# A change to a kernel

A Trainium2 kernel in raw Bass. Each change is traced through the code before it is run; then its result is given, and at the end why.

## The inputs

From the reference program:

~~~python
kernel_name = 'mk_vit_tower_d1_tok_img768_r4_5db87c'
~~~

The reference program's inputs, by name, type and shape:

~~~text
x: float32 [4, 3, 112, 112]
L0_tok_w: float32 [192, 3, 8, 8]
L0_tok_b: float32 [192]
L0_attn_qkv_w: float32 [576, 192]
L0_attn_qkv_b: float32 [576]
L0_attn_out_w: float32 [192, 192]
L0_attn_out_b: float32 [192]
L0_ffn_Wr: float32 [16, 192]
L0_ffn_W1: float32 [16, 192, 768]
L0_ffn_b1: float32 [16, 768]
L0_ffn_W2: float32 [16, 768, 192]
L0_ffn_b2: float32 [16, 192]
~~~

## The kernel

This version passes the check below. Parts that the changes do not touch are left out, as marked.

~~~python
from contextlib import ExitStack
import concourse.bass as bass
from concourse import mybir
F32 = mybir.dt.float32
BF16 = mybir.dt.bfloat16
U32 = mybir.dt.uint32
I32 = mybir.dt.int32
ALU = mybir.AluOpType
ACT = mybir.ActivationFunctionType
AX = mybir.AxisListType.X
P = 128
IMG = 4
TP = 98
NQ = 2 * TP
NT = 2 * IMG
TOK = NT * TP
D = 192
KC = 96
H, HD = 12, 16
G6 = 6
QK = ("query", "key")
PARTS = 3
STACK = (((0, 1, 0), (1, 1, 0), (2, 1, 0), (3, 1, 1), (4, 1, 1), (5, 1, 2)),
         ((0, 3, 0), (3, 2, 0), (5, 1, 0)))
LOW = 32
NE, FF = 16, 768
FC = FF // P
CAP = P
NOV = 12
ROW = D + 2
RING = 8
EOG = 4
LAST = NE - 1
W2R = FC * D + FC
XS_LOADS = ((0, 1), (1, 4), (4, 10), (10, 16))
AWAKE = {("A1", 0): 2, ("A3", 0): 4, ("A1", 1): 2, ("A3", 1): 8,
         ("D1", 3): 2, ("D2", 3): 3, ("D3", 3): 22, ("E1", 3): 3, ("E2", 3): 12}
AWAKE_MAXIMA = (1, 0, 0, 0)
AWAKE_TOKENS = 16
AWAKE_COUNTS = 26
WARM_SCALES = 2
GROUP = 4
PROBS = 2 * GROUP
MAGIC = 12582912.0
BIG = 65536.0
LARGE = 1e30
EPS = 1e-5
PADS_TOKENS, PADS = 2, 12
C_ID, C_MAGIC, C_REV, C_E128, C_THR, C_TRI16, C_OVC, C_I12, C_LT = 0, 128, 140, 156, 172, 178, 434, 450, 462
C_N = C_LT + TP
def schedule():
    order = [(kind, b, 0) for b in range(2) for kind in ("A1", "A2q", "A2k", "A3")]
    for b in range(-1, IMG + 1):
# ... lines 54 to 59 left out
        elif b < IMG:
            beside = {0: [("E1", b - 2)], 2: [("E2", b - 2)], 3: [("G", b - 2)], 4: [("D1", b - 1)],
                      5: [("E3", b - 2), ("D2", b - 1)], 6: [("D3", b - 1), ("L", b - 1)],
                      8: [("E1", b - 1)], 9: [("E2", b - 1), ("G", b - 1)], 11: [("E3", b - 1)]}
        else:
            beside = {0: [("D1", b - 1), ("D2", b - 1), ("D3", b - 1), ("L", b - 1), ("E1", b - 1)]}
        if b == 0:
# ... lines 67 to 75 left out
    order += [("E2", IMG - 1, 0), ("G", IMG - 1, 0), ("E3", IMG - 1, 0)]
    return order
def vit_block(nc, xp, wtok, tokb, wqkv, qkb, vb, wout, outb, wr, w1, w2, b2, consts, out):
    order = schedule()
# ... lines 80 to 86 left out
    with ExitStack() as ctx:
        def sb(name, shape, dt=F32):
            return ctx.enter_context(nc.sbuf_tensor(name, shape, dt))
        def sem(name):
            return ctx.enter_context(nc.semaphore(name))
        ps = ctx.enter_context(nc.psum_tensor("ps", [P, 8, 512], F32))
        halves_out = nc.dram_tensor("halves_out", (2 * TOK + (EOG + 1) * CAP, D), F32, kind="Internal").ap()
        slots = nc.dram_tensor("slots", ((NE + NOV) * CAP, ROW), F32, kind="Internal").ap()
        parts_out = nc.dram_tensor("parts_out", (IMG, 2, 2, PARTS * KC, NQ), BF16, kind="Internal").ap()
# ... lines 96 to 143 left out
        lexp, top_sel, others, second_sel = (
            sb(n, [TP, 2, NE]) for n in ("lexp", "top_sel", "others", "second_sel"))
        oh = sb("oh", [TP, 2, NT, NE])
        maskb = sb("maskb", [TP, 2, NE], BF16)
        acc = sb("acc", [TP, IMG + 1, NE], BF16)
        rkv = sb("rkv", [TP, NT, NE])
        big = sb("big", [TP, 2, NE])
        sel = sb("sel", [TP, 2, 2, NE])
        slotf = sb("slotf", [TP, IMG, 2, 2])
        slotu = sb("slotu", [TP, IMG, 2, 2], U32)
        tokid = sb("tokid", [TP, 2, NT], U32)
        padrow = sb("padrow", [P, EOG + 1, ROW])
        ring1 = sb("ring1", [KC, RING, 2 * FF])
        ring2 = sb("ring2", [P, RING, W2R])
        ringb = sb("ringb", [P, RING, D])
        taken = [0]
        def view(width):
            taken[0] += width
            return room[:, taken[0] - width:taken[0]]
        xs = view(NE * ROW).rearrange("p (e c) -> p e c", e=NE)
        xsT = view(4 * CAP)[0:KC, :].rearrange("p (b k n) -> p b k n", b=2, k=2)
        hT = view(FC * CAP).rearrange("p (m n) -> p m n", m=FC)
        eo = view(2 * D).rearrange("p (b d) -> p b d", b=2)
        eog = view((EOG + 1) * D).rearrange("p (b d) -> p b d", b=EOG + 1)
        token_no = qk_room[:, :]
        one_hot, last_id = parts_room[:, 0:TOK], parts_room[:, TOK:TOK + 2]
        split_in = [x_sb[0:TP, 0:NT * D].rearrange("p (t d) -> p t d", t=NT), h]
        extra_cmp = view(NE * NE)[0:TP, :]
        extra_e = view(3 * NE)[0:TP, :].rearrange("p (i e) -> p i e", i=3)
        extra_val = view(2 * NT * NE)[0:TP, :].rearrange("p (i t e) -> p i t e", i=2, t=NT)
        extra_sel = view(2 * NT * NE)[0:TP, :].rearrange("p (k t e) -> p k t e", k=2, t=NT)
        extra_slotf = view(2 * NT)[0:TP, :].rearrange("p (k t) -> p k t", k=2)
        extra_slot = view(2 * NT)[0:TP, :].bitcast(U32).rearrange("p (k t) -> p k t", k=2)
        extra_idf = view(NOV + 1)[0:1, :]
        extra_id = view(NOV + 1)[0:1, :].bitcast(I32)
        ident = con[:, C_ID:C_ID + P]
        con_in, x_in, wt_in, small_in, row_in, pad_in = (sem(n) for n in
            ("con_in", "x_in", "wt_in", "small_in", "row_in", "pad_in"))
        ring_in = [sem(f"ring_in{i}") for i in range(RING)]
        scales_ready, clipped, weights_quantised = sem("scales_ready"), sem("clipped"), sem("weights_quantised")
        dve_link, pool_link = sem("dve_link"), sem("pool_link")
        pool_set = sem("pool_set")
        padded = sem("padded")
        amax_ready, amax_turned, scale_diag, scale_spread, quantised = (sem(n) for n in
            ("amax_ready", "amax_turned", "scale_diag", "scale_spread", "quantised"))
        tok_done, h_ready, xn1_ready = sem("tok_done"), sem("h_ready"), sem("xn1_ready")
        misc_ready = sem("misc_ready")
        bank_read = [sem(f"bank_read{i}") for i in range(2)]
        hb_ready, moments_ready, rstd_ready = sem("hb_ready"), sem("moments_ready"), sem("rstd_ready")
        whole_ready, parts_ready, parts_stored, stack_in = ([sem(f"{n}_{i}") for i in QK] for n in
            ("whole_ready", "parts_ready", "parts_stored", "stack_in"))
        mxp_ready, pick_ready = sem("mxp_ready"), sem("pick_ready")
        s_done, mx_ready = sem("s_done"), sem("mx_ready")
        st_done, exp_done, pv_done, oT_ready = (sem(n) for n in ("st_done", "exp_done", "pv_done", "oT_ready"))
        xn2_ready, lexp_ready, mask_ready, slot_ready, base_ready, rows_ready = (sem(n) for n in
            ("xn2_ready", "lexp_ready", "mask_ready", "slot_ready", "base_ready", "rows_ready"))
        halves_zeroed, scattered = sem("halves_zeroed"), sem("scattered")
        xs_in = [sem(f"xs_in{i}") for i in range(len(XS_LOADS))]
        t_done, xsT_ready, w1_done, gelu_done, w2_done, eo_ready, eog_ready = (sem(n) for n in
            ("t_done", "xsT_ready", "w1_done", "gelu_done", "w2_done", "eo_ready", "eog_ready"))
        added = [sem(f"added{i}") for i in range(EOG)]
        numbered, ids_known, chosen = sem("numbered"), sem("ids_known"), sem("chosen")
        halves_in = [sem(f"halves_in{c}") for c in range(IMG)]
        last_sum, picked, summed, out_ready, out_done = (sem(n) for n in
            ("last_sum", "picked", "summed", "out_ready", "out_done"))
        acc_ready, counted, counts_read, extra_known, extra_scattered = (sem(n) for n in
            ("acc_ready", "counted", "counts_read", "extra_known", "extra_scattered"))
        extra_seen, extras_out = sem("extra_seen"), sem("extras_out")
        second_known, second_ready, gates_ready = sem("second_known"), sem("second_ready"), sem("gates_ready")
        extra_in, extra_turned, extra_x, extra_w1, extra_gelu, extra_w2, extra_sum, extra_out, extra_added = (
            sem(n) for n in ("extra_in", "extra_turned", "extra_x", "extra_w1", "extra_gelu", "extra_w2",
                             "extra_sum", "extra_out", "extra_added"))
        def load_of(e):
            return next(i for i, (first, end) in enumerate(XS_LOADS) if first <= e < end)
        block = ctx.enter_context(nc.Block())
        def bank_of(kind, b, i=0):
            return 6 + piece[(kind, b, i)] % 2
        def bank_is_free(pe, kind, b, i=0):
            n = piece[(kind, b, i)]
            if n >= 2:
                pe.wait_ge(bank_read[n % 2], n // 2)
        def prob(n):
            return probs[n // GROUP % 2][:, n % GROUP]
        def computed(eng, kind, b, i=0):
            eng.wait_ge(misc_ready, piece[(kind, b, i)] + 1)
        def read_out(eng, kind, b, i=0):
            n = piece[(kind, b, i)]
            eng.wait_ge(bank_read[n % 2], n // 2 + 1)
        def freed_by(kind, b, i=0):
            return bank_read[piece[(kind, b, i)] % 2]
        def side(e):
            return (e + e // LAST) % 2
        def extra_tiles(eng):
            eng.wait_ge(extra_known, 1)
            return eng.value_load(extra_id[0:1, NOV:NOV + 1], min_val=0, max_val=NOV)
        def later_tiles(eng, n, tile):
            with eng.If(n > 1):
                with eng.Fori(1, NOV) as i:
                    with eng.If(i < n):
                        tile(i)
        @block.sync
        def _(sp):
# ... lines 246 to 250 left out
            def load_first(e):
                r = e % RING
                sp.dma_start(ring1[:, r, :], w1[e]).then_inc(ring_in[r], 16)
            def load_second(e):
                r = e % RING
                sp.dma_start(ring2[:, r, :], w2[e]).then_inc(ring_in[r], 16)
                sp.dma_start(ringb[:, r, :], b2[e:e + 1, :].to_broadcast([P, D])).then_inc(ring_in[r], 16)
            def restack(b):
                for i, name in enumerate(QK):
# ... lines 260 to 262 left out
                if b >= 3:
                    sp.wait_ge(st_done, H * (b - 2))
                for i, stack in ((0, qst), (1, kst)):
                    sp.wait_ge(parts_stored[i], 16 * (b + 1))
                    for row, many, part in STACK[i]:
                        sp.dma_start(stack[HD * row:HD * (row + many), b % 3, :, :]
                                     .rearrange("p (g h) n -> p g (h n)", g=2),
                                     parts_out[b, i, :, KC * part:KC * (part + many), :]
# ... lines 271 to 289 left out
            for e in range(RING, NE):
                sp.wait_ge(eo_ready, e - RING + 1)
                load_first(e)
                load_second(e)
            def load_extra(i):
                e = sp.value_load(extra_id[0:1, bass.ds(i, 1)], min_val=0, max_val=NE - 1)
                sp.dma_start(ring1[:, 0, :], w1[bass.ds(e, 1), :, :].rearrange("e p f -> (e p) f")
                             ).then_inc(extra_in, 16)
                sp.dma_start(ring2[:, 0, :], w2[bass.ds(e, 1), :, :].rearrange("e p f -> (e p) f")
                             ).then_inc(extra_in, 16)
                sp.dma_start(ringb[:, 0, :], b2[bass.ds(e, 1), :].to_broadcast([P, D])).then_inc(extra_in, 16)
                sp.dma_start(xs[:, 0, :], slots[bass.ds(i * CAP + NE * CAP, CAP), :]).then_inc(extra_in, 16)
            n = extra_tiles(sp)
            with sp.If(n > 0):
                sp.wait_ge(eo_ready, RING + 1)
                sp.wait_ge(added[0], 16)
                sp.wait_ge(extra_scattered, 16 * 2 * NT)
                load_extra(0)
            def extra_tile(i):
                sp.wait_ge(extra_added, 16 * i)
                load_extra(i)
            later_tiles(sp, n, extra_tile)
            for i in range(EOG):
                sp.wait_ge(added[i], 16 * len(range(i, LAST, EOG)))
            sp.wait_ge(extras_out, 1)
            sp.wait_ge(base_ready, IMG)
# ... lines 316 to 326 left out
        def image(ap, b):
            return ap.rearrange("p (k n) -> p k n", k=2)[:, :, NQ * b:NQ * (b + 1)]
        def first_guess(engine, tiles, link):
            some = slice(tiles[0], tiles[-1] + 1)
            var, y = nw[:, 0, some], rstd[:, some]
            link(engine.tensor_scalar(var, mv[:, some, 1], EPS, None, ALU.add))
            link(engine.tensor_scalar(y.bitcast(I32), var.bitcast(I32), -0.5, float(0x5F3759DF),
                                      ALU.mult, ALU.add))
            return var, y, nw[:, 1, some]
        def split(engine, i, link):
            engine.tensor_tensor(parts[:, i, :, 1, :], qk[:, i, :, :], parts[:, i, :, 0, :], ALU.subtract)
            link(engine.tensor_tensor(qk[:, i, :, :], qk[:, i, :, :], parts[:, i, :, 0, :], ALU.subtract))
            engine.tensor_tensor(parts[:, i, :, 2, :], qk[:, i, :, :], parts[:, i, :, 1, :],
                                 ALU.subtract).then_inc(parts_ready[i], 1)
        @block.gpsimd
        def _(pool):
# ... lines 343 to 372 left out
            def link(ins):
                pool_links[0] += 1
                ins.then_inc(pool_link, 1)
                pool.wait_ge(pool_link, pool_links[0])
            pool.wait_ge(row_in, 64)
            for kind, b, _ in order:
# ... lines 379 to 405 left out
                if kind == "E3":
# ... lines 407 to 416 left out
                    for i in range(2):
                        for k in range(2):
                            nc.gpsimd.indirect_dma_start(
                                slots, bass.IndirectOffsetOnAxis(slotu[:, b, k, i:i + 1], axis=0),
                                rows[k][:, 2 * b + i, :], None,
                                bounds_check=NE * CAP - 1, oob_is_err=False).then_inc(scattered, 16)
            pool.wait_ge(halves_zeroed, 16)
            for e in range(LAST):
# ... lines 425 to 430 left out
                if e < NT:
                    with pool.If(n > 0):
                        for k in range(2):
                            nc.gpsimd.indirect_dma_start(
                                slots, bass.IndirectOffsetOnAxis(extra_slot[:, k, e:e + 1], axis=0),
                                rows[k][:, e, :], None,
                                bounds_check=(NE + NOV) * CAP - 1, oob_is_err=False).then_inc(extra_scattered, 16)
                if e == NT:
                    nc.gpsimd.iota(token_no.bitcast(I32), pattern=[[1, TOK]], base=0,
                                   channel_multiplier=0).then_inc(numbered, 1)
            def extra_tile(i):
                pool.wait_ge(extra_out, i + 1)
                pool.sem_inc(extra_seen, 1)
                nc.gpsimd.indirect_dma_start(
                    halves_out, bass.IndirectOffsetOnAxis(xs[:, 0, ROW - 1:ROW].bitcast(U32), axis=0),
                    eog[:, EOG, :], None).then_inc(extra_added, 16)
                pool.wait_ge(extra_added, 16 * i + 16)
# ... lines 448 to 451 left out
        def bring_group(act, group):
            act.wait_ge(pv_done, group + 1)
            b = group // 3
            if b >= 2:
                computed(act, "D1", b - 2, 1)
            nc.scalar.copy(oT[:, b % 2, group % 3, :],
                           ps[:, 4 + group % 2, 0:NQ]).then_inc(oT_ready, 1)
        @block.scalar
        def _(act):
# ... lines 461 to 479 left out
            for kind, b, s in order:
# ... lines 481 to 517 left out
                        read_out(act, "E2", b - 1)
                    nc.scalar.copy(xn2T[0:KC, :, :], pb).then_inc(freed_by(kind, b), 1)
                if kind == "E2":
                    read_out(act, "E2", b)
                    nc.scalar.activation(lexp[:, :, :], lg[:, :, :], ACT.Exp).then_inc(lexp_ready, 1)
                if kind == "G":
                    act.wait_ge(second_known, b + 1)
                    nc.scalar.activation(second_exp[:, :], second[:, :], ACT.Exp).then_inc(second_ready, 1)
            nc.scalar.activation(warm[:, 1:2], padrow[:, 0, 0:1], ACT.Gelu)
            def extra_tile(i):
                for m in range(FC):
                    act.wait_ge(extra_w1, FC * i + m + 1)
                    nc.scalar.activation(hT[:, m, :], ps[:, m % 4, 0:CAP], ACT.Gelu,
                                         bias=ring2[:, 0, FC * D + m:FC * D + m + 1]).then_inc(extra_gelu, 1)
                act.wait_ge(extra_w2, i + 1)
                nc.scalar.copy(warm[0:1, 1:2], con[0:1, 0:1])
            for e in range(NE):
                if e == RING:
                    n = extra_tiles(act)
                if e == LAST:
                    with act.If(n > 0):
                        act.wait_ge(w2_done, LAST)
                        extra_tile(0)
                    later_tiles(act, n, extra_tile)
                act.wait_ge(ring_in[e % RING], 48 * (e // RING + 1))
                for m in range(FC):
                    act.wait_ge(w1_done, FC * e + m + 1)
                    if m == 0 and e:
                        act.wait_ge(w2_done, e)
                    nc.scalar.activation(hT[:, m, :],
                                         ps[:, (FC * e + m) % 4, 0:CAP],
                                         ACT.Gelu, bias=ring2[:, e % RING, FC * D + m:FC * D + m + 1]
                                         ).then_inc(gelu_done, 1)
        @block.vector
        def _(dve):
            links = [0]
            def link(ins):
                links[0] += 1
                ins.then_inc(dve_link, 1)
                dve.wait_ge(dve_link, links[0])
            V = nc.vector
            link(V.memset(ones[:, :], 1.0))
            link(V.memset(acc[:, 0, :], 0.0))
# ... lines 561 to 577 left out
            dve.wait_ge(scales_ready, 1)
            halves = wt_sb[:, :].rearrange("p (k n) -> p k n", k=2)
            V.tensor_scalar(halves, halves, sc[0:KC, 4:5], 127.0, ALU.mult, ALU.min).then_inc(dve_link, 1)
            links[0] += 1
            for b in range(IMG):
# ... lines 583 to 585 left out
                if b == 0:
                    dve.wait_ge(dve_link, links[0] - 1)
                    link(V.tensor_scalar(halves, halves, -127.0, MAGIC, ALU.max, ALU.add))
                    V.tensor_scalar(wtq[0:KC, :, :], halves, MAGIC, None, ALU.subtract).then_inc(weights_quantised, 1)
                else:
                    dve.wait_ge(dve_link, links[0])
                V.tensor_scalar(image(x_sb[0:KC, :], b), image(x_sb[0:KC, :], b), -127.0, MAGIC,
                                ALU.max, ALU.add).then_inc(clipped, 1)
            def embed(b):
                dve.wait_ge(tok_done, b + 1)
                V.scalar_tensor_tensor(h[:, 2 * b:2 * b + 2, :],
                                       ps[0:TP, b, 0:2 * D].rearrange("p (t d) -> p t d", t=2), sc[0:TP, 2:3],
                                       rowb[:, 0, :].unsqueeze(1).to_broadcast([TP, 2, D]),
                                       ALU.mult, ALU.add).then_inc(h_ready, 1)
            def moments(tiles, link_last):
                for t in tiles:
                    last = V.bn_stats(stats[:, t, :], h[:, t, :])
                link(last)
                for t in tiles:
                    last = V.bn_aggr(mv[:, t, :], stats[:, t, :])
                link_last(last)
            def inverse_root(tiles):
                var, y, t = first_guess(V, tiles, link)
                for _ in range(3):
                    link(V.tensor_tensor(t, y, y, ALU.mult))
                    link(V.scalar_tensor_tensor(t, t, -0.5, var, ALU.mult, ALU.mult))
                    link(V.scalar_tensor_tensor(y, t, 1.5, y, ALU.add, ALU.mult))
            def normalise(tiles, dst, done):
                for t in tiles:
                    V.tensor_scalar(dst[:, t, 0:D], h[:, t, :], mv[:, t, 0:1], rstd[:, t:t + 1],
                                    ALU.subtract, ALU.mult).then_inc(done, 1)
            def layernorm(tiles, dst, done):
                moments(tiles, link)
                inverse_root(tiles)
                normalise(tiles, dst, done)
            def over_experts(ap):
                return ap.unsqueeze(2).to_broadcast([TP, 2, NE])
            def constant(c):
                return con[0:TP, c:c + NE].unsqueeze(1).to_broadcast([TP, 2, NE])
# ... lines 625 to 653 left out
            def place(b):
                t2 = slice(2 * b, 2 * b + 2)
                ranks = ps[0:TP, bank_of("E3", b), 0:2 * NE].rearrange("p (t e) -> p t e", t=2)
                link(V.tensor_scalar(big[:, :, :], ranks, float(CAP), BIG, ALU.is_ge, ALU.mult))
                V.tensor_tensor(rkv[:, t2, :], ranks, constant(C_E128), ALU.add).then_inc(freed_by("E3", b), 1)
                read_out(dve, "E3", b)
                link(V.tensor_tensor(big[:, :, :], big[:, :, :], rkv[:, t2, :], ALU.add))
                for k in range(2):
                    last = V.tensor_tensor(sel[:, k, :, :], oh[:, k, t2, :], big[:, :, :], ALU.mult)
                link(last)
                link(V.tensor_reduce(slotf[:, b, :, :], sel[:, :, :, :], AX, ALU.add))
                V.tensor_copy(slotu[:, b, :, :], slotf[:, b, :, :]).then_inc(slot_ready, 1)
# ... lines 666 to 675 left out
            for kind, b, i in order:
# ... lines 677 to 717 left out
                if kind == "D3":
# ... lines 719 to 724 left out
                    if b < IMG - 2:
                        moments(range(2 * b, 2 * b + 2), lambda last: last.then_inc(moments_ready, 1))
                    else:
                        moments(range(2 * b, 2 * b + 2), link)
                        inverse_root(range(2 * b, 2 * b + 2))
# ... lines 730 to 732 left out
                    normalise(range(2 * b, 2 * b + 2), rows[0], xn2_ready)
                if kind == "E2":
                    computed(dve, kind, b)
                    choose(b)
                if kind == "E3":
                    computed(dve, kind, b)
                    place(b)
            def bring_tokens(e):
                dve.wait_ge(t_done, e + 1)
                if e >= 2:
                    dve.wait_ge(w1_done, FC * (e - 1 + e // LAST))
                V.tensor_copy(xsT[:, side(e), :, :],
                              ps[0:KC, 6 + side(e), 0:2 * CAP].rearrange("p (k n) -> p k n", k=2)
                              ).then_inc(xsT_ready, 1)
            dve.wait_ge(counted, 1)
            cmp6 = extra_cmp[:, 0:NE * 6].rearrange("p (e j) -> p e j", j=6)
            V.tensor_tensor(cmp6, ps[0:TP, 5, 0:NE].unsqueeze(2).to_broadcast([TP, NE, 6]),
                                con[0:TP, C_THR:C_THR + 6].unsqueeze(1).to_broadcast([TP, NE, 6]),
                                ALU.is_gt).then_inc(counts_read, 1)
            def find_extra():
                of, upto, start = (extra_e[:, i, :] for i in range(3))
                dve.wait_ge(counts_read, 1)
                link(V.tensor_reduce(of, cmp6, AX, ALU.add))
                square = extra_cmp.rearrange("p (e f) -> p e f", e=NE)
                link(V.tensor_tensor(square, of.unsqueeze(1).to_broadcast([TP, NE, NE]),
# ... lines 758 to 760 left out
                link(V.tensor_tensor(start, upto, of, ALU.subtract))
                link(V.scalar_tensor_tensor(start, start, float(CAP), con[0:TP, C_OVC:C_OVC + NE],
                                            ALU.mult, ALU.add))
                def all_tiles(ap):
                    return ap.unsqueeze(1).to_broadcast([TP, NT, NE])
                val, small = extra_val[:, 0, :, :], extra_val[:, 1, :, :]
                link(V.tensor_tensor(small, rkv[:, :, :], all_tiles(con[0:TP, C_E128:C_E128 + NE]), ALU.subtract))
                link(V.tensor_scalar(small, small, float(CAP), BIG, ALU.is_lt, ALU.mult))
                link(V.tensor_tensor(val, rkv[:, :, :], all_tiles(start), ALU.add))
                link(V.tensor_tensor(val, val, small, ALU.add))
# ... lines 771 to 774 left out
                link(V.tensor_copy(extra_slot, extra_slotf))
                table = extra_cmp[0:1, 0:NOV * NE].rearrange("p (i e) -> p i e", i=NOV)
                link(V.tensor_tensor(table, upto[0:1, :].unsqueeze(1).to_broadcast([1, NOV, NE]),
                                     con[0:1, C_I12:C_I12 + NOV].unsqueeze(2).to_broadcast([1, NOV, NE]),
                                     ALU.is_le))
                link(V.tensor_reduce(extra_idf[:, 0:NOV], table, AX, ALU.add))
                link(V.tensor_scalar(extra_idf[:, 0:NOV], extra_idf[:, 0:NOV], float(NE - 1), None, ALU.min))
                link(V.tensor_copy(extra_idf[:, NOV:NOV + 1], upto[0:1, NE - 1:NE]))
                V.tensor_copy(extra_id, extra_idf).then_inc(extra_known, 1)
            def bring_extra(i):
                dve.wait_ge(extra_turned, i + 1)
                V.tensor_copy(xsT[:, 1, :, :],
                              ps[0:KC, 7, 0:2 * CAP].rearrange("p (k n) -> p k n", k=2)).then_inc(extra_x, 1)
            def add_bias(e):
                dve.wait_ge(w2_done, e + 1)
                dve.wait_ge(ring_in[e % RING], 48 * (e // RING + 1))
                return V.tensor_tensor(eo[:, side(e), :], ps[:, 4 + side(e), 0:D], ringb[:, e % RING, :], ALU.add)
            def extra_tile(i):
                dve.wait_ge(extra_w2, i + 1)
                V.tensor_tensor(eo[:, 1, :], ps[:, 5, 0:D], ringb[:, 0, :], ALU.add).then_inc(extra_sum, 1)
                dve.wait_ge(extra_sum, i + 1)
                V.tensor_scalar(eog[:, EOG, :], eo[:, 1, :], xs[:, 0, D:D + 1], None,
                                ALU.mult).then_inc(extra_out, 1)
            def later_tile(i):
                bring_extra(i)
                extra_tile(i)
            def pick_last():
                dve.wait_ge(numbered, 1)
                dve.wait_ge(xs_in[load_of(LAST)], 16)
                V.tensor_copy(one_hot, token_no.bitcast(I32)).then_inc(ids_known, 1)
                link(V.tensor_copy(last_id[:, 0:1], xs[:, LAST, ROW - 1:ROW].bitcast(U32)))
                link(V.tensor_scalar(last_id[:, 1:2], last_id[:, 0:1], float(TOK), float(-TOK), ALU.is_ge, ALU.mult))
                link(V.tensor_tensor(last_id[:, 0:1], last_id[:, 0:1], last_id[:, 1:2], ALU.add))
                dve.wait_ge(ids_known, 1)
                V.tensor_scalar(one_hot, one_hot, last_id[:, 0:1], xs[:, LAST, D:D + 1],
                                ALU.is_equal, ALU.mult).then_inc(chosen, 1)
            bring_tokens(0)
            for e in range(LAST):
                if e + 1 < LAST:
                    bring_tokens(e + 1)
                else:
                    with dve.If(n > 0):
                        bring_extra(0)
                    bring_tokens(LAST)
                if e == 0:
                    find_extra()
                if e == RING:
                    n = extra_tiles(dve)
                add_bias(e).then_inc(eo_ready, 1)
                dve.wait_ge(eo_ready, e + 1)
                dve.wait_ge(xs_in[load_of(e)], 16)
                if e >= EOG:
                    dve.wait_ge(added[e % EOG], 16 * (e // EOG))
                V.tensor_scalar(eog[:, e % EOG, :], eo[:, e % 2, :], xs[:, e, D:D + 1], None,
                                ALU.mult).then_inc(eog_ready, 1)
                if e == LAST - 3:
                    pick_last()
            with dve.If(n > 0):
                extra_tile(0)
            later_tiles(dve, n, later_tile)
            add_bias(LAST).then_inc(last_sum, 1)
            for c in range(IMG):
                two = slice(2 * c, 2 * c + 2)
# ... lines 838 to 847 left out
        def _(pe):
            mm, tr = nc.tensor.matmul, nc.tensor.transpose
            def stay_awake(count, bank=5):
                for _ in range(count):
                    mm(ps[:, bank, :], wtq[:, 0, 0:P], con[:, 0:256].bitcast(BF16), start=True, stop=True)
            def warm_up(columns):
                mm(ps[:, 7, 0:columns], ones[:, :], con[:, 0:columns], start=True, stop=True)
            pe.wait_ge(con_in, 16)
            pe.wait_ge(amax_ready, 2)
            tr(ps[0:2, 5, 0:KC], amax[:, :], ident[0:KC, 0:KC]).then_inc(amax_turned, 1)
            pe.wait_ge(scale_diag, 1)
            mm(ps[:, 5, 256:258], ones[0:2, :], qs[:, 2:4], start=True, stop=True).then_inc(scale_spread, 1)
            for _ in range(WARM_SCALES):
                warm_up(4 * P)
# ... lines 862 to 892 left out
            for kind, b, s in order:
# ... lines 894 to 960 left out
                if kind == "D1":
                    pe.wait_ge(oT_ready, 3 * (b + 1))
                    for t in range(2):
                        bank_is_free(pe, kind, b, t)
                        for r in range(3):
                            last = tr(ps[0:TP, bank_of(kind, b, t), P * r:P * (r + 1)],
                                      oT[:, b % 2, r, TP * t:TP * (t + 1)], ident)
                        last.then_inc(misc_ready, 1)
                if kind == "D2":
                    read_out(pe, "D1", b, 0)
                    read_out(pe, "D1", b, 1)
                    for k in range(2):
                        for t in range(2):
                            last = tr(ps[0:KC, bank, NQ * k + TP * t:NQ * k + TP * (t + 1)],
                                      otok[:, t, KC * k:KC * (k + 1)], ident[0:TP, 0:TP])
                    last.then_inc(misc_ready, 1)
                if kind == "D3":
                    read_out(pe, "D2", b)
                    for t in range(2):
                        for k in range(2):
                            last = mm(ps[0:TP, bank, D * t:D * (t + 1)], oTT[:, k, TP * t:TP * (t + 1)],
                                      wo_sb[:, k, :], start=(k == 0), stop=(k == 1))
                    last.then_inc(misc_ready, 1)
                if kind == "E1":
                    pe.wait_ge(xn2_ready, 2 * (b + 1))
                    for k in range(2):
                        for t in range(2):
                            last = tr(ps[0:KC, bank, NQ * k + TP * t:NQ * k + TP * (t + 1)],
                                      rows[0][:, 2 * b + t, KC * k:KC * (k + 1)], ident[0:TP, 0:TP])
                    last.then_inc(misc_ready, 1)
                if kind == "E2":
                    read_out(pe, "E1", b)
                    for t in range(2):
                        for k in range(2):
                            last = mm(ps[0:TP, bank, NE * t:NE * (t + 1)], xn2T[:, k, TP * t:TP * (t + 1)],
                                      wr_sb[:, k, :], start=(k == 0), stop=(k == 1))
                    last.then_inc(misc_ready, 1)
                stay_awake(AWAKE.get((kind, b), 0))
                if kind == "E3":
                    pe.wait_ge(mask_ready, b + 1)
                    if b:
                        pe.wait_ge(acc_ready, b)
                    mm(ps[0:TP, bank, 0:NE], ltb[:, :], maskb[:, 0, :], start=True, stop=False)
                    mm(ps[0:TP, bank, 0:NE], onesb[:, :], acc[:, b, :], start=False, stop=True)
                    mm(ps[0:TP, bank, NE:2 * NE], ltb[:, :], maskb[:, 1, :], start=True, stop=False)
                    mm(ps[0:TP, bank, NE:2 * NE], onesb[:, :], maskb[:, 0, :], start=False, stop=False)
                    mm(ps[0:TP, bank, NE:2 * NE], onesb[:, :], acc[:, b, :], start=False,
                       stop=True).then_inc(misc_ready, 1)
            pe.wait_ge(acc_ready, IMG)
            mm(ps[0:TP, 5, 0:NE], onesb[:, :], acc[:, IMG, :], start=True, stop=True).then_inc(counted, 1)
            pe.wait_ge(counts_read, 1)
            stay_awake(AWAKE_COUNTS)
            def turn_tokens(e):
                pe.wait_ge(xs_in[load_of(e)], 16)
                if e >= 2:
                    pe.wait_ge(xsT_ready, e - 1 + e // LAST)
                for k in range(2):
                    last = tr(ps[0:KC, 6 + side(e), CAP * k:CAP * (k + 1)], xs[:, e, KC * k:KC * (k + 1)], ident)
                last.then_inc(t_done, 1)
            def turn_extra(i):
                pe.wait_ge(extra_in, 64 * i + 64)
                for k in range(2):
                    last = tr(ps[0:KC, 7, CAP * k:CAP * (k + 1)], xs[:, 0, KC * k:KC * (k + 1)], ident)
                last.then_inc(extra_turned, 1)
            def extra_tile(i):
                pe.wait_ge(extra_x, i + 1)
                for m in range(FC):
                    if m >= 4:
                        pe.wait_ge(extra_gelu, FC * i + m - 3)
                    for k in range(2):
                        last = mm(ps[:, m % 4, 0:CAP], ring1[:, 0, FF * k + P * m:FF * k + P * (m + 1)],
                                  xsT[:, 1, k, :], start=(k == 0), stop=(k == 1))
                    last.then_inc(extra_w1, 1)
                for m in range(FC):
                    pe.wait_ge(extra_gelu, FC * i + m + 1)
                    last = mm(ps[:, 5, 0:D], hT[:, m, :], ring2[:, 0, D * m:D * (m + 1)],
                              start=(m == 0), stop=(m == FC - 1))
                last.then_inc(extra_w2, 1)
            def later_tile(i):
                turn_extra(i)
                extra_tile(i)
            turn_tokens(0)
            for e in range(NE):
                r = e % RING
                if e == RING:
                    n = extra_tiles(pe)
                pe.wait_ge(ring_in[r], 48 * (e // RING + 1))
                pe.wait_ge(xsT_ready, e + 1)
                for m in range(FC):
                    if FC * e + m >= 4:
                        pe.wait_ge(gelu_done, FC * e + m - 3)
                    for k in range(2):
                        last = mm(ps[:, (FC * e + m) % 4, 0:CAP],
                                  ring1[:, r, FF * k + P * m:FF * k + P * (m + 1)], xsT[:, side(e), k, :],
                                  start=(k == 0), stop=(k == 1))
                    last.then_inc(w1_done, 1)
                if e + 1 == LAST:
                    with pe.If(n > 0):
                        pe.wait_ge(xsT_ready, LAST - 1)
                        turn_extra(0)
                if e + 1 < NE:
                    turn_tokens(e + 1)
                if e >= 2:
                    pe.wait_ge(eo_ready, e - 1 + e // LAST)
                for m in range(FC):
                    pe.wait_ge(gelu_done, FC * e + m + 1)
                    last = mm(ps[:, 4 + side(e), 0:D], hT[:, m, :], ring2[:, r, D * m:D * (m + 1)],
                              start=(m == 0), stop=(m == FC - 1))
                last.then_inc(w2_done, 1)
                if e + 1 == LAST:
                    with pe.If(n > 0):
                        pe.wait_ge(eo_ready, LAST - 1)
                        extra_tile(0)
                    later_tiles(pe, n, later_tile)
            pe.wait_ge(chosen, 1)
            pe.wait_ge(last_sum, 1)
            pe.wait_ge(gelu_done, FC * NE)
            for t in range(NT):
                last = mm(ps[0:TP, t // 2, D * (t % 2):D * (t % 2 + 1)], one_hot[:, TP * t:TP * (t + 1)],
                          eo[:, side(LAST), :], start=True, stop=True)
                if t % 2:
                    last.then_inc(picked, 1)
def constants():
    import numpy as np
    c = np.zeros((P, C_N), np.float32)
    p = np.arange(P)
    c[:, C_ID:C_ID + P] = np.eye(P)
    c[:, C_MAGIC] = -MAGIC
    e = np.arange(NE)
    c[:, C_REV:C_REV + NE] = NE - e
    c[:, C_E128:C_E128 + NE] = CAP * e
    c[:, C_THR:C_THR + 6] = CAP * np.arange(1, 7)
    c[:, C_TRI16:C_TRI16 + NE * NE] = (e[None, :] <= e[:, None]).reshape(-1)
    c[:, C_OVC:C_OVC + NE] = (NE - 1) * CAP - CAP * e
    c[:, C_I12:C_I12 + NOV] = np.arange(NOV)
    c[:, C_LT:C_LT + TP] = p[:, None] < np.arange(TP)[None, :]
    return c
def kernel(**inputs):
    import numpy as np
    import concourse.bacc as bacc
    from concourse import mybir as mb
    from concourse.bass_utils import run_bass_kernel_spmd as run
    a = {k: np.asarray(v) for k, v in inputs.items()}
    def chunks(m):
        return m.reshape(2, KC, m.shape[1]).transpose(1, 0, 2)
    x = a["x"].reshape(IMG, 3, 14, 8, 14, 8).transpose(1, 3, 5, 0, 2, 4).reshape(D, TOK)
    w1 = a["L0_ffn_W1"].reshape(NE, 2, KC, FF).transpose(0, 2, 1, 3).reshape(NE, KC, 2 * FF)
    w2 = a["L0_ffn_W2"].reshape(NE, FC, P, D).transpose(0, 2, 1, 3).reshape(NE, P, FC * D)
    b1 = a["L0_ffn_b1"].reshape(NE, FC, P).transpose(0, 2, 1)
    order = np.arange(3 * D)
    order[:2 * D] = order[:2 * D].reshape(4, G6, HD).transpose(0, 2, 1).reshape(-1)
    qkv_w, qkv_b = a["L0_attn_qkv_w"][order], a["L0_attn_qkv_b"][order]
    data = {
        "xp": chunks(x).reshape(KC, 2 * TOK),
        "wtok": chunks(a["L0_tok_w"].reshape(D, D).T).reshape(KC, 2 * D),
        "tokb": a["L0_tok_b"].reshape(1, D),
        "wqkv": chunks(qkv_w.T),
        "qkb": qkv_b[:2 * D].reshape(4, KC).T,
        "vb": qkv_b[2 * D:].reshape(1, D),
        "wout": chunks(a["L0_attn_out_w"].T),
        "outb": a["L0_attn_out_b"].reshape(1, D),
        "wr": chunks(a["L0_ffn_Wr"].T),
        "w1": w1,
        "w2": np.concatenate([w2, b1], axis=2),
        "b2": a["L0_ffn_b2"],
        "consts": constants(),
# ... lines 1127 to 1129 left out
    for name, v in data.items():
        v = np.ascontiguousarray(v)
        arrays[name] = v
        args.append(nc.dram_tensor(name, v.shape, mb.dt.from_np(v.dtype), kind="ExternalInput").ap())
    args.append(nc.dram_tensor("out", (TOK, D), mb.dt.float32, kind="ExternalOutput").ap())
    vit_block(nc, *args)
    r = run(nc, [arrays], core_ids=[0])
    return r.results[0]["out"][:TOK].reshape(IMG, NQ, D)
~~~

## The check

Each version is built for the chip and then run in the instruction-level simulator with its race detector on. The run must end, and the outputs must be finite and agree with the reference within bounds. A version can fail by a data race, a semaphore race, a deadlock, NaN or inf, wrong values, a read of memory that it has not written, or a refusal by the build. The simulator fills memory that was never written with NaN and refuses most reads of bytes that still belong to an earlier tile.

## Change 1, to the kernel above

~~~diff
--- before.py
+++ after.py
@@ -32,6 +32,9 @@
 EOG = 4
 LAST = NE - 1
 W2R = FC * D + FC
+HALF = P // 2
+W1R = FC // 2 * 3 * P
+SLOTS = ((0, 0), (0, 1), (1, 0), (1, 1), (2, 0), (2, 1), (0, 2), (1, 2), (2, 2))
 XS_LOADS = ((0, 1), (1, 4), (4, 10), (10, 16))
 AWAKE = {("A1", 0): 2, ("A3", 0): 4, ("A1", 1): 2, ("A3", 1): 8,
          ("D1", 3): 2, ("D2", 3): 3, ("D3", 3): 22, ("E1", 3): 3, ("E2", 3): 12}
@@ -153,7 +156,7 @@
         slotu = sb("slotu", [TP, IMG, 2, 2], U32)
         tokid = sb("tokid", [TP, 2, NT], U32)
         padrow = sb("padrow", [P, EOG + 1, ROW])
-        ring1 = sb("ring1", [KC, RING, 2 * FF])
+        ring1 = sb("ring1", [P, RING, W1R])
         ring2 = sb("ring2", [P, RING, W2R])
         ringb = sb("ringb", [P, RING, D])
         taken = [0]
@@ -161,7 +164,7 @@
             taken[0] += width
             return room[:, taken[0] - width:taken[0]]
         xs = view(NE * ROW).rearrange("p (e c) -> p e c", e=NE)
-        xsT = view(4 * CAP)[0:KC, :].rearrange("p (b k n) -> p b k n", b=2, k=2)
+        xsT = view(4 * CAP).rearrange("p (b k n) -> p b k n", b=2, k=2)
         hT = view(FC * CAP).rearrange("p (m n) -> p m n", m=FC)
         eo = view(2 * D).rearrange("p (b d) -> p b d", b=2)
         eog = view((EOG + 1) * D).rearrange("p (b d) -> p b d", b=EOG + 1)
@@ -208,6 +211,7 @@
             ("last_sum", "picked", "summed", "out_ready", "out_done"))
         acc_ready, counted, counts_read, extra_known, extra_scattered = (sem(n) for n in
             ("acc_ready", "counted", "counts_read", "extra_known", "extra_scattered"))
+        halves_done, extra_halves = sem("halves_done"), sem("extra_halves")
         extra_seen, extras_out = sem("extra_seen"), sem("extras_out")
         second_known, second_ready, gates_ready = sem("second_known"), sem("second_ready"), sem("gates_ready")
         extra_in, extra_turned, extra_x, extra_w1, extra_gelu, extra_w2, extra_sum, extra_out, extra_added = (
@@ -527,7 +531,7 @@
             def extra_tile(i):
                 for m in range(FC):
                     act.wait_ge(extra_w1, FC * i + m + 1)
-                    nc.scalar.activation(hT[:, m, :], ps[:, m % 4, 0:CAP], ACT.Gelu,
+                    nc.scalar.activation(hT[:, m, :], ps[:, m, 0:CAP], ACT.Gelu,
                                          bias=ring2[:, 0, FC * D + m:FC * D + m + 1]).then_inc(extra_gelu, 1)
                 act.wait_ge(extra_w2, i + 1)
                 nc.scalar.copy(warm[0:1, 1:2], con[0:1, 0:1])
@@ -545,7 +549,7 @@
                     if m == 0 and e:
                         act.wait_ge(w2_done, e)
                     nc.scalar.activation(hT[:, m, :],
-                                         ps[:, (FC * e + m) % 4, 0:CAP],
+                                         ps[:, m, 0:CAP],
                                          ACT.Gelu, bias=ring2[:, e % RING, FC * D + m:FC * D + m + 1]
                                          ).then_inc(gelu_done, 1)
         @block.vector
@@ -742,7 +746,7 @@
                 if e >= 2:
                     dve.wait_ge(w1_done, FC * (e - 1 + e // LAST))
                 V.tensor_copy(xsT[:, side(e), :, :],
-                              ps[0:KC, 6 + side(e), 0:2 * CAP].rearrange("p (k n) -> p k n", k=2)
+                              ps[:, 7, 0:2 * CAP].rearrange("p (k n) -> p k n", k=2)
                               ).then_inc(xsT_ready, 1)
             dve.wait_ge(counted, 1)
             cmp6 = extra_cmp[:, 0:NE * 6].rearrange("p (e j) -> p e j", j=6)
@@ -784,14 +788,14 @@
             def bring_extra(i):
                 dve.wait_ge(extra_turned, i + 1)
                 V.tensor_copy(xsT[:, 1, :, :],
-                              ps[0:KC, 7, 0:2 * CAP].rearrange("p (k n) -> p k n", k=2)).then_inc(extra_x, 1)
+                              ps[:, 0, 0:2 * CAP].rearrange("p (k n) -> p k n", k=2)).then_inc(extra_x, 1)
             def add_bias(e):
                 dve.wait_ge(w2_done, e + 1)
                 dve.wait_ge(ring_in[e % RING], 48 * (e // RING + 1))
-                return V.tensor_tensor(eo[:, side(e), :], ps[:, 4 + side(e), 0:D], ringb[:, e % RING, :], ALU.add)
+                return V.tensor_tensor(eo[:, side(e), :], ps[:, 6, 0:D], ringb[:, e % RING, :], ALU.add)
             def extra_tile(i):
                 dve.wait_ge(extra_w2, i + 1)
-                V.tensor_tensor(eo[:, 1, :], ps[:, 5, 0:D], ringb[:, 0, :], ALU.add).then_inc(extra_sum, 1)
+                V.tensor_tensor(eo[:, 1, :], ps[:, 7, 0:D], ringb[:, 0, :], ALU.add).then_inc(extra_sum, 1)
                 dve.wait_ge(extra_sum, i + 1)
                 V.tensor_scalar(eog[:, EOG, :], eo[:, 1, :], xs[:, 0, D:D + 1], None,
                                 ALU.mult).then_inc(extra_out, 1)
@@ -1010,30 +1014,38 @@
             mm(ps[0:TP, 5, 0:NE], onesb[:, :], acc[:, IMG, :], start=True, stop=True).then_inc(counted, 1)
             pe.wait_ge(counts_read, 1)
             stay_awake(AWAKE_COUNTS)
+            def turn(bank, tokens):
+                tr(ps[:, bank, 0:CAP], tokens[:, 0:P], ident)
+                return tr(ps[:, bank, CAP:2 * CAP], tokens[:, HALF:D], ident)
+            def first_layer(r, tokens, done, halves, count):
+                for pair, slot in SLOTS:
+                    even, odd = ps[:, 2 * pair, 0:CAP], ps[:, 2 * pair + 1, 0:CAP]
+                    at = P * (3 * pair + slot)
+                    upper, lower = ring1[0:HALF, r, at:at + P], ring1[HALF:P, r, at:at + P]
+                    if slot == 2:
+                        pe.wait_ge(halves, 3 * count + pair + 1)
+                    mm(odd if slot == 2 else even, upper, tokens[0:HALF, slot % 2, :],
+                       start=(slot == 0), stop=(slot == 2))
+                    last = mm(even if slot == 2 else odd, lower, tokens[HALF:P, 1 - slot % 2, :],
+                              start=(slot == 0), stop=(slot == 2))
+                    if slot == 1:
+                        last.then_inc(halves, 1)
+                    if slot == 2:
+                        last.then_inc(done, 2)
             def turn_tokens(e):
                 pe.wait_ge(xs_in[load_of(e)], 16)
-                if e >= 2:
-                    pe.wait_ge(xsT_ready, e - 1 + e // LAST)
-                for k in range(2):
-                    last = tr(ps[0:KC, 6 + side(e), CAP * k:CAP * (k + 1)], xs[:, e, KC * k:KC * (k + 1)], ident)
-                last.then_inc(t_done, 1)
+                if e:
+                    pe.wait_ge(xsT_ready, e)
+                turn(7, xs[:, e, 0:D]).then_inc(t_done, 1)
             def turn_extra(i):
                 pe.wait_ge(extra_in, 64 * i + 64)
-                for k in range(2):
-                    last = tr(ps[0:KC, 7, CAP * k:CAP * (k + 1)], xs[:, 0, KC * k:KC * (k + 1)], ident)
-                last.then_inc(extra_turned, 1)
+                turn(0, xs[:, 0, 0:D]).then_inc(extra_turned, 1)
             def extra_tile(i):
                 pe.wait_ge(extra_x, i + 1)
-                for m in range(FC):
-                    if m >= 4:
-                        pe.wait_ge(extra_gelu, FC * i + m - 3)
-                    for k in range(2):
-                        last = mm(ps[:, m % 4, 0:CAP], ring1[:, 0, FF * k + P * m:FF * k + P * (m + 1)],
-                                  xsT[:, 1, k, :], start=(k == 0), stop=(k == 1))
-                    last.then_inc(extra_w1, 1)
+                first_layer(0, xsT[:, 1, :, :], extra_w1, extra_halves, i)
                 for m in range(FC):
                     pe.wait_ge(extra_gelu, FC * i + m + 1)
-                    last = mm(ps[:, 5, 0:D], hT[:, m, :], ring2[:, 0, D * m:D * (m + 1)],
+                    last = mm(ps[:, 7, 0:D], hT[:, m, :], ring2[:, 0, D * m:D * (m + 1)],
                               start=(m == 0), stop=(m == FC - 1))
                 last.then_inc(extra_w2, 1)
             def later_tile(i):
@@ -1046,30 +1058,25 @@
                     n = extra_tiles(pe)
                 pe.wait_ge(ring_in[r], 48 * (e // RING + 1))
                 pe.wait_ge(xsT_ready, e + 1)
-                for m in range(FC):
-                    if FC * e + m >= 4:
-                        pe.wait_ge(gelu_done, FC * e + m - 3)
-                    for k in range(2):
-                        last = mm(ps[:, (FC * e + m) % 4, 0:CAP],
-                                  ring1[:, r, FF * k + P * m:FF * k + P * (m + 1)], xsT[:, side(e), k, :],
-                                  start=(k == 0), stop=(k == 1))
-                    last.then_inc(w1_done, 1)
+                if e:
+                    pe.wait_ge(gelu_done, FC * e)
+                first_layer(r, xsT[:, side(e), :, :], w1_done, halves_done, e)
                 if e + 1 == LAST:
                     with pe.If(n > 0):
-                        pe.wait_ge(xsT_ready, LAST - 1)
+                        pe.wait_ge(gelu_done, FC * e + 1)
                         turn_extra(0)
                 if e + 1 < NE:
                     turn_tokens(e + 1)
-                if e >= 2:
-                    pe.wait_ge(eo_ready, e - 1 + e // LAST)
+                if e:
+                    pe.wait_ge(eo_ready, e)
                 for m in range(FC):
                     pe.wait_ge(gelu_done, FC * e + m + 1)
-                    last = mm(ps[:, 4 + side(e), 0:D], hT[:, m, :], ring2[:, r, D * m:D * (m + 1)],
+                    last = mm(ps[:, 6, 0:D], hT[:, m, :], ring2[:, r, D * m:D * (m + 1)],
                               start=(m == 0), stop=(m == FC - 1))
                 last.then_inc(w2_done, 1)
                 if e + 1 == LAST:
                     with pe.If(n > 0):
-                        pe.wait_ge(eo_ready, LAST - 1)
+                        pe.wait_ge(xsT_ready, NE)
                         extra_tile(0)
                     later_tiles(pe, n, later_tile)
             pe.wait_ge(chosen, 1)
@@ -1104,7 +1111,10 @@
     def chunks(m):
         return m.reshape(2, KC, m.shape[1]).transpose(1, 0, 2)
     x = a["x"].reshape(IMG, 3, 14, 8, 14, 8).transpose(1, 3, 5, 0, 2, 4).reshape(D, TOK)
-    w1 = a["L0_ffn_W1"].reshape(NE, 2, KC, FF).transpose(0, 2, 1, 3).reshape(NE, KC, 2 * FF)
+    thirds = a["L0_ffn_W1"].reshape(NE, 3, HALF, FC // 2, 2, P).transpose(1, 4, 0, 2, 3, 5)
+    upper = np.stack([thirds[0, 0], thirds[1, 0], thirds[0, 1]], axis=3)
+    lower = np.stack([thirds[2, 1], thirds[1, 1], thirds[2, 0]], axis=3)
+    w1 = np.concatenate([upper, lower], axis=1).reshape(NE, P, W1R)
     w2 = a["L0_ffn_W2"].reshape(NE, FC, P, D).transpose(0, 2, 1, 3).reshape(NE, P, FC * D)
     b1 = a["L0_ffn_b1"].reshape(NE, FC, P).transpose(0, 2, 1)
     order = np.arange(3 * D)
~~~

### Trace

1. The hunks, in order.
- Constants: `HALF`=64, `W1R`=3·3·128=1152, and `SLOTS` of nine (pair, slot) entries.
- `ring1` goes from [96, 8, 1536] to [128, 8, 1152]. `xsT` goes from 96 to 128 partitions in the same columns.
- Two new semaphores, `halves_done` and `extra_halves`.
- ScalarE: Gelu reads bank m, for experts and for extras.
- VectorE: `bring_tokens` reads bank 7, `bring_extra` bank 0, `add_bias` bank 6, and the extra sum bank 7.
- TensorE: new `turn` and `first_layer`, changed waits, second layer in bank 6, extra second layer in bank 7.
- Host: `w1` is repacked to (16, 128, 1152).

2. Space and shapes. `ring1` takes 8·1152·4=36864 bytes per partition against 49152 before, so it shrinks. `w1[e]` is [128, 1152] and matches `ring1[:, r, :]`. In `load_extra`, `w1[bass.ds(e, 1), :, :].rearrange("e p f -> (e p) f")` is also [128, 1152]. `xsT` spans the same 4·CAP columns of `room`, whose rows cover 128 because `xs` takes all of them. Whether a left-out line also uses `ring1` cannot be seen.

3. Values. `tr(ps[:, bank, 0:CAP], tokens[:, 0:P], ident)` puts features 0..127 on partitions. The second transpose takes 64..191. So in `xsT` k=0 holds third 0 below and third 1 above, and k=1 holds third 1 and third 2.
- Slot 0: upper weight `thirds[0, 0]` with `tokens[0:HALF, 0]`, third 0 into even. Lower `thirds[2, 1]` with `tokens[HALF:P, 1]`, third 2 into odd.
- Slot 1: upper `thirds[1, 0]` with k=1, third 1 into even. Lower `thirds[1, 1]` with k=0, third 1 into odd.
- Slot 2: upper `thirds[0, 1]` with k=0, third 0 into odd. Lower `thirds[2, 0]` with k=1, third 2 into even.

Each bank receives thirds 0, 1 and 2 once.

4. Host layout. The reshape (NE, 3, 64, 3, 2, 128) followed by transpose (1,4,0,2,3,5) gives [third, parity, NE, 64, pair, 128]. `np.stack(..., axis=3)` gives [NE, 64, pair, slot, 128], and the concat makes 128 rows. Offset 128·(3·pair+slot) agrees with `at`. Hidden column 128·(2·pair+parity) agrees with bank 2·pair+parity=m, and with the bias column and `hT` index m.

5. Row tiles and banks. Does any bank get written by both row tiles at once? Slots 0 and 1 keep upper on even and lower on odd. Slot 2 swaps. The Trainium skill's PSUM page says different row tiles may not access one bank at the same time. Pair 0 at expert e: `last.then_inc(halves, 1)` sits on lower slot 1, and `pe.wait_ge(halves, 3 * count + pair + 1)` precedes the swap. The increments come in order pair 0, 1, 2, so e=0 waits 1, 2, 3, e=7 waits 22, 23, 24, and e=15 waits 46, 47, 48. The upper slot-1 matmul carries no increment, but it is issued before the lower one; the TensorE page states that matmuls complete in program order even across tiles. The collision question closes on that wait.

6. Accumulation. Slot 0 has start=True on each bank, and each bank holds one group of three. Output M=128 covers all four quadrants. Two open groups never share a bank.

7. `w1_done`. `last.then_inc(done, 2)` runs three times, 6 per expert, so `FC * e + m + 1` holds. m=0 and m=1 at e=0 need 1 and 2; both pass at 2, when banks 0 and 1 are both finished (upper odd precedes lower even). m=2 needs 3 and passes at 4. An increment of 2 on a compute instruction: the skill's overview names 1 for compute semaphores without describing a refusal of others. This remains a small uncertainty about the builder, and the waits themselves are sound.

8. Expert banks 0 to 5. At e≥1 TensorE waits `gelu_done, FC * e`, so every Gelu of e-1 has read its bank. First trip: bank 5 was read for counts (`pe.wait_ge(counts_read, 1)`), then `stay_awake` wrote it from TensorE. `xsT_ready` ≥ 1 depends on `t_done`, a later matrix completion, so those writes are over before the row-tiled ones. Bank 4's readers are `bring_group` copies; D1 of image 3 waits `oT_ready` 12, the last group. Both new expert banks are free.

9. Bank 7. `turn_tokens(1)` waits `xsT_ready` 1, `turn_tokens(8)` waits 8, `turn_tokens(15)` waits 15: each time VectorE has copied the previous turn out. For e=0, `xs_in` follows the scatter, hence `place(3)`, the final rank read. With a single transpose bank, could a cycle form? TensorE at e=3 turns 4 after `xsT_ready` 4, and it already waited for 4 before the first layer. No new blocking arises.

10. Bank 6. Second layer e waits `eo_ready, e`, so `add_bias(e-1)` has read. At e=1 VectorE trip 0 does `bring_tokens(1)` (`t_done` 2, available from TensorE trip 0) and then `add_bias(0)` (`w2_done` 1). At e=15 it needs `eo_ready` 15, from trip 14. That trip needs `t_done` 16, `w1_done` 90 and `w2_done` 15, all from TensorE's trip 14. No cycle.

11. `xsT` reuse. `bring_tokens(2)` overwrites side 0 after `w1_done` 6. `bring_tokens(15)`, side 0 again, waits 90, which is expert 14 complete. The counter reaches the multiple of 6 only on the last lower matmul, so no reader is left.

12. Extra tile 0. Bank 0 is written by `turn_extra(0)` after `gelu_done` 85, the Gelu that read bank 0 for e=14. `bring_extra(0)` writes `xsT` side 1, last read by expert 13, earlier in TensorE order than `extra_turned`. Then `pe.wait_ge(xsT_ready, NE)`: VectorE supplies 16 in trip 14 right after `bring_extra(0)`, before `add_bias(14)`, so it does not hang. It frees bank 7 for the extra second layer. `extra_x` frees bank 0, and the expert 14 second layer already waited for all Gelus, freeing 1 to 5.

13. Later extras. Tile i-1's second layer waited `extra_gelu` 6i, so banks 0 to 5 are read before `turn_extra(i)`. Bank 7 of tile i-1 is read by the VectorE sum, and VectorE waits `extra_sum` before `bring_extra(i)`, whose `extra_x` TensorE awaits. `extra_halves` runs 3i+1..3i+3. At e=15, first-layer banks are free since all `extra_gelu` waits passed; ScalarE leaves its extras after `extra_w2`, so it rewrites `hT` safely.

14. Operands. Both matmul operands start at partition 0 or both at 64, with K=64; the skill lists 0/32/64/96 as tile starts. Outputs are 128 fp32 columns from partition 0, inside one bank. Final picks use banks 0 to 3 after `gelu_done` 96.

15. Weighing. No fault appears. The riskiest new access is the slot-2 swap of row tiles between even and odd banks, closed by `pe.wait_ge(halves, 3 * count + pair + 1)`. The residue is the builder's or detector's view of the increment by 2 and of K=64 fp32 tiles. The forecast is a pass.

Verdict before the run: it passes the check (chance of passing: 86 in 100).

### Result

The version passed the check. It also gave the right result on a Trainium2 chip.

## Why change 1 passed

A near version failed with a data race:

~~~text
PsumBankConflict: PSUM bank conflict (core 0): PE WRITE(ps) and the earlier PE WRITE(ps) both use PSUM bank 1, partitions 0-31, and nothing orders them: the earlier instruction is PE instruction #706 and engine PE is only synchronized with PE instructions through #702. PSUM collision: two Tensor Engine matmuls from different row tiles (stationary operands at SBUF partitions 64 and 0, tiling mode 64x128) write the same PSUM bank quadrant (partitions 0-127 and 0-127) without ordering. The PE array runs different row tiles of one tiling mode concurrently; on trn2 this is NRT error 1004 (PSUM_COLLISION) at 4 or more fp32 columns per matmul and silently wrong sums at 1-2 columns.
[cut]
~~~

From that version to this one:

~~~diff
--- before.py
+++ after.py
@@ -35,5 +35,5 @@
 HALF = P // 2
 W1R = FC // 2 * 3 * P
-SLOTS = ((0, 0), (0, 1), (1, 0), (1, 1), (0, 2), (2, 0), (2, 1), (1, 2), (2, 2))
+SLOTS = ((0, 0), (0, 1), (1, 0), (1, 1), (2, 0), (2, 1), (0, 2), (1, 2), (2, 2))
 XS_LOADS = ((0, 1), (1, 4), (4, 10), (10, 16))
 AWAKE = {("A1", 0): 2, ("A3", 0): 4, ("A1", 1): 2, ("A3", 1): 8,
@@ -212,4 +212,5 @@
         acc_ready, counted, counts_read, extra_known, extra_scattered = (sem(n) for n in
             ("acc_ready", "counted", "counts_read", "extra_known", "extra_scattered"))
+        halves_done, extra_halves = sem("halves_done"), sem("extra_halves")
         extra_seen, extras_out = sem("extra_seen"), sem("extras_out")
         second_known, second_ready, gates_ready = sem("second_known"), sem("second_ready"), sem("gates_ready")
@@ -1017,13 +1018,17 @@
                 tr(ps[:, bank, 0:CAP], tokens[:, 0:P], ident)
                 return tr(ps[:, bank, CAP:2 * CAP], tokens[:, HALF:D], ident)
-            def first_layer(r, tokens, done):
+            def first_layer(r, tokens, done, halves, count):
                 for pair, slot in SLOTS:
                     even, odd = ps[:, 2 * pair, 0:CAP], ps[:, 2 * pair + 1, 0:CAP]
                     at = P * (3 * pair + slot)
                     upper, lower = ring1[0:HALF, r, at:at + P], ring1[HALF:P, r, at:at + P]
+                    if slot == 2:
+                        pe.wait_ge(halves, 3 * count + pair + 1)
                     mm(odd if slot == 2 else even, upper, tokens[0:HALF, slot % 2, :],
                        start=(slot == 0), stop=(slot == 2))
                     last = mm(even if slot == 2 else odd, lower, tokens[HALF:P, 1 - slot % 2, :],
                               start=(slot == 0), stop=(slot == 2))
+                    if slot == 1:
+                        last.then_inc(halves, 1)
                     if slot == 2:
                         last.then_inc(done, 2)
@@ -1038,5 +1043,5 @@
             def extra_tile(i):
                 pe.wait_ge(extra_x, i + 1)
-                first_layer(0, xsT[:, 1, :, :], extra_w1)
+                first_layer(0, xsT[:, 1, :, :], extra_w1, extra_halves, i)
                 for m in range(FC):
                     pe.wait_ge(extra_gelu, FC * i + m + 1)
@@ -1056,5 +1061,5 @@
                 if e:
                     pe.wait_ge(gelu_done, FC * e)
-                first_layer(r, xsT[:, side(e), :, :], w1_done)
+                first_layer(r, xsT[:, side(e), :, :], w1_done, halves_done, e)
                 if e + 1 == LAST:
                     with pe.If(n > 0):
~~~

The riskiest place is slot 2 of `first_layer`, where the two row tiles swap banks. In slots 0 and 1 `upper` (partitions 0 to 63) writes `even` and `lower` (64 to 127) writes `odd`; slot 2 reverses this. The deciding rule, stated by the message and the PSUM skill page, is that different row tiles of one tiling mode may not write one PSUM bank quadrant without ordering.

Here the slot-1 `lower` matmul carries `last.then_inc(halves, 1)`, and `pe.wait_ge(halves, 3 * count + pair + 1)` precedes the swap. Pair increments come in order 0, 1, 2, so the waits for expert 0 are 1, 2, 3 and for expert 15 are 46, 47, 48. The slot-1 `upper` matmul is issued earlier, and the TensorE page gives completion in program order.

The near version lacked `halves` altogether. Its message names bank 1 and stationary operands at partitions 64 and 0: bank 1 is `odd` of pair 0, written by `lower` in slots 0 and 1 and by `upper` in slot 2. The earlier write #706 is likely the slot-1 `lower` matmul. Four matmuls of pair 1 stood between the two writes, and that distance did not order them. The new `SLOTS` order widens the distance for pair 0 to eight; the wait does the ordering. No run of the new order without the wait is shown.

The trace in hindsight. The forecast was right. Step 5 decided it: it found the bank swap, named the row-tile rule and closed it on the `halves` wait. The pass on simulator and chip settles step 7's doubt about `then_inc(done, 2)` and step 15's about K=64 fp32 tiles. Step 9's claim that `xs_in` follows the scatter and step 2's remark on other uses of `ring1` rest on left-out lines, and step 8's last `oT_ready` wait takes the left-out `order` lines on trust.

To carry over. When a matmul is split over K into row tiles of one tiling mode that swap accumulation banks, check for a semaphore wait or an explicit drain between the last write of one row tile to a bank and the first write of the other; matmuls of that mode placed in between do not order them.
